# A change to a kernel

A Trainium2 kernel in raw Bass. Each change is traced through the code before it is run; then its result is given, and at the end why.

## The inputs

The reference program's inputs, by name, type and shape:

~~~text
L0_attn_x: float32 [2, 2048, 256]
L0_attn_qkv_w: float32 [768, 256]
L0_attn_qkv_b: float32 [768]
L0_attn_out_w: float32 [256, 256]
L0_attn_out_b: float32 [256]
L0_ffn_router_w0: float32 [256, 32]
L0_ffn_wg0: float32 [32, 256, 128]
L0_ffn_wu0: float32 [32, 256, 128]
L0_ffn_wd0: float32 [32, 128, 256]
L0_ffn_router_w1: float32 [256, 32]
L0_ffn_wg1: float32 [32, 256, 128]
L0_ffn_wu1: float32 [32, 256, 128]
L0_ffn_wd1: float32 [32, 128, 256]
L1_attn_Wq: float32 [256, 256]
L1_attn_Wk: float32 [256, 256]
L1_attn_Wv: float32 [256, 256]
L1_attn_Wb: float32 [256, 16]
L1_attn_Wg: float32 [256, 16]
L1_attn_Wo: float32 [256, 256]
L1_attn_bo: float32 [256]
L1_attn_ln1_g: float32 [256]
L1_attn_ln1_b: float32 [256]
L1_attn_ln2_g: float32 [256]
L1_attn_ln2_b: float32 [256]
L1_attn_w1: float32 [256, 1024]
L1_attn_b1: float32 [1024]
L1_attn_w2: float32 [1024, 256]
L1_attn_b2: float32 [256]
L1_ffn_norm_g: float32 [256]
L1_ffn_norm_b: float32 [256]
L1_ffn_slot_g: float32 [256]
L1_ffn_slot_b: float32 [256]
L1_ffn_scale: float32 [1]
L1_ffn_slot_embeds: float32 [16, 64, 256]
L1_ffn_Wg: float32 [16, 256, 512]
L1_ffn_bg: float32 [16, 512]
L1_ffn_Wu: float32 [16, 256, 512]
L1_ffn_bu: float32 [16, 512]
L1_ffn_Wd: float32 [16, 512, 256]
L1_ffn_bd: float32 [16, 256]
~~~

## The kernel

This version passes the check below. Parts that the changes do not touch are left out, as marked.

~~~python
from contextlib import ExitStack
import numpy as np
import concourse.bass as bass
from concourse import mybir
F32 = mybir.dt.float32
BF16 = mybir.dt.bfloat16
I32 = mybir.dt.int32
U32 = mybir.dt.uint32
ALU = mybir.AluOpType
ACT = mybir.ActivationFunctionType
X = mybir.AxisListType.X
P = 128
# ... lines 13 to 15 left out
S = 2048
T = B * S
NT = T // P
ST = S // P
# ... lines 20 to 29 left out
    def before(self, t, back=None):
        back = self.ahead if back is None else back
        return t * self.per + (self.ahead - back + 1) * self.per
class Transfers:
    def __init__(self, sems, per=1, soft=False):
        self.sems, self.per, self.primed, self.ring = sems, per, 0 if soft else 32, len(sems)
# ... lines 36 to 38 left out
    def at(self, t, p):
        step = 32 // self.ring
# ... lines 41 to 45 left out
    def before(self, t, p):
        step = 32 // self.ring
# ... lines 48 to 65 left out
class Semaphores:
# ... lines 67 to 72 left out
    def take(self, name, soft=False):
        if soft:
            return self.lasting.enter_context(self.nc.semaphore(name))
# ... lines 76 to 85 left out
class Phase:
    def __init__(self, nc, name, sems):
        self.nc, self.name, self.sems, self.ctx = nc, name, sems, ExitStack()
# ... lines 89 to 93 left out
    def sb(self, name, shape, dt=F32):
        return self.ctx.enter_context(self.nc.sbuf_tensor(f"{self.name}_{name}", shape, dt))
    def ps(self, name, shape, dt=F32):
        return self.ctx.enter_context(self.nc.psum_tensor(f"{self.name}_{name}", shape, dt))
# ... lines 98 to 118 left out
GP = GT * P
# ... lines 120 to 135 left out
def rope_tables():
# ... lines 137 to 141 left out
    both = np.stack([lay(cos), lay(sin)], axis=1)
# ... lines 143 to 289 left out
def phase_attention(nc, sems, qk_sb, v_sb, o_sb, ident, ident_bf, zeros, slots_x, slots_y, zeroed):
# ... lines 291 to 309 left out
    with Phase(nc, "att", sems) as ph:
# ... lines 311 to 385 left out
        def _(pool):
# ... lines 387 to 409 left out
            def split_keys(n, h, p):
# ... lines 411 to 424 left out
                pool.tensor_copy(ks[:, :, 1:6:4, :], ks[:, :, 0:1, :].to_broadcast([P, ST, 2, HD])).then_inc(split_k.sem, 1)
# ... lines 426 to 454 left out
            def step(n, h, p, j, left, first):
# ... lines 456 to 477 left out
        def _(pe):
# ... lines 479 to 505 left out
            def first_pass(n, p, i):
                tile, c = divmod(i, CH)
# ... lines 508 to 514 left out
            def score(n, p, j, q):
                chunk, group = divmod(j, GS)
# ... lines 517 to 523 left out
            def against_v(n, p, j):
                chunk, group = divmod(j, GS)
# ... lines 526 to 535 left out
            def step(n, h, p, j, left, first):
                c, g = divmod(j, GS)
# ... lines 538 to 546 left out
                if g == 1 and not (first and c == 0):
# ... lines 548 to 565 left out
                elif not first:
# ... lines 567 to 580 left out
            heads(step)(pe)
        @block.scalar
        def _(act):
# ... lines 584 to 600 left out
            def step(n, h, p, j, left, first):
                c, g = divmod(j, GS)
# ... lines 603 to 608 left out
                if g == 0 and not (first and c == 0):
# ... lines 610 to 625 left out
            heads(step)(act)
        @block.vector
        def _(v):
# ... lines 629 to 636 left out
            def reduce(n, p, i):
                tile, c = divmod(i, CH)
                v.wait_ge(max_scores.sem, max_scores.at(n, i + 1))
                v.tensor_reduce(maxes[:, p, tile, c:c + 1], ps_m[bank(p, i)][:, :], X, ALU.max).then_inc(reduced.sem, 1)
                if i % UI == UI - 1:
                    find_max(n, p, i // UI)
            def find_max(n, p, c):
                v.wait_ge(reduced.sem, reduced.at(n, (c + 1) * UI))
                v.wait_ge(max_split.sem, max_split.at(n, 4 * (c - 1)))
                v.tensor_reduce(neg_max[:, c % 2, :], maxes[:, p, c * WT:(c + 1) * WT, :], X, ALU.max,
                                negate=True).then_inc(max_found.sem, 1)
            def output(n, chunk):
                v.wait_ge(o_turned.sem, o_turned.at(n, chunk + 1))
                v.wait_ge(o_out.sem, o_out.at(n, 2 * chunk - 2))
                v.tensor_reduce(o_sum[:, chunk % 2, :, :],
                                ps_tro[:, :].rearrange("q (t g e) -> q t e g", t=WT, g=GK)[:, :, 0:HD + 1, :],
                                X, ALU.add).then_inc(o_summed.sem, 1)
            def step(n, h, p, j, left, first):
                c, g = divmod(j, GS)
# ... lines 656 to 658 left out
                if g == 1 and not (first and c == 0):
# ... lines 660 to 662 left out
            heads(step)(v)
            v.wait_ge(o_out.sem, o_out.at(2 * H - 1))
            v.reciprocal(sums[:, :, :], sums[:, :, :]).then_inc(divided, 1)
            v.wait_ge(divided, 1)
            out = o_sb[:, :, :].rearrange("q n (h d) -> q (n h) d", h=H)
            v.tensor_tensor(out, out, sums[:, :, :].rearrange("q n h -> q (n h)").unsqueeze(2).to_broadcast([P, NT * H, HD]),
                            ALU.mult).then_inc(divided, 1)
E = 32
G = 2
GE = G * E
TOPK = 2
HID = 128
SLOT_TILES = T * TOPK // P + E
SLOTS = SLOT_TILES * P
def phase_route(nc, sems, x, o_sb, out_w, out_b, routers, x1_sb, xn_sb, lg_sb, top_val, top_idx, ident):
    N = NT // GT
    with Phase(nc, "route", sems) as ph:
        w_in = ph.sb("w_in", [P, KD, D])
        w_t = ph.sb("w_t", [P, KD, D])
        r_w = ph.sb("r_w", [P, KD, GE])
# ... lines 683 to 698 left out
        ps_l = [ph.ps(f"ps_l{i}", [P, GT, 2 * GE]) for i in range(2)]
# ... lines 700 to 720 left out
        def _(sp):
# ... lines 722 to 724 left out
            for g, r in enumerate(routers):
                sp.dma_start(r_w[:, :, g * E:(g + 1) * E], r.rearrange("(k p) e -> p k e", p=P)).then_inc(consts_in, 16)
# ... lines 727 to 732 left out
        def _(pool):
# ... lines 734 to 738 left out
            def add_bias(t, p):
                pool.wait_ge(x_landed.sems[p], x_landed.at(t, p))
                pool.tensor_tensor(x_in[:, p, :, :], x_in[:, p, :, :], bias[:, :, :].to_broadcast([P, GT, D]), ALU.add).then_inc(x_b_ready.sem, 1)
# ... lines 742 to 746 left out
        def _(pe):
# ... lines 748 to 768 left out
            def route(t, p):
# ... lines 770 to 777 left out
                for i in range(GT):
                    for k in range(KD):
                        mm = pe.matmul(ps_l[p][:, i, 0:GE], turn_t[:, 1, k, i * P:(i + 1) * P], r_w[:, k, :], start=(k == 0), stop=(k == KD - 1))
# ... lines 781 to 783 left out
        def _(act):
# ... lines 785 to 799 left out
            def keep_x(t, p):
# ... lines 801 to 806 left out
                nc.scalar.copy(flat(xn_sb[:, bass.ds(t * GT, GT), :]), flat(xn[:, p, :, :])).then_inc(kept_xn.sem, 1)
            staged(act, N, fetch, keep_o, keep_x)
        @block.vector
        def _(v):
# ... lines 811 to 819 left out
            def top(t, p):
                v.wait_ge(routed.sem, routed.at(t))
                hold(v, gate)
                v.tensor_copy(lg_sb[:, bass.ds(t * GT, GT), :], ps_l[p][:, :, 0:GE]).then_inc(topped.sem, 1)
                v.wait_ge(topped.sem, topped.before(t, 1))
                hold(v, gate)
                for i in range(GT):
                    for g in range(G):
                        v.max(val8[:, i, g, :], ps_l[p][:, i, g * E:(g + 1) * E]).then_inc(topped.sem, 1)
                v.wait_ge(topped.sem, topped.at(t, 1 + G * GT))
                hold(v, gate)
                for i in range(GT):
                    for g in range(G):
                        v.max_index(idx8[:, i, g, :], val8[:, i, g, :], ps_l[p][:, i, g * E:(g + 1) * E]).then_inc(topped.sem, 1)
                v.wait_ge(topped.sem, topped.at(t, 1 + 2 * G * GT))
                hold(v, gate)
                v.tensor_copy(top_val[:, bass.ds(t * GT, GT), :, :].rearrange("q n g k -> q (n g) k"),
                              val8[:, :, :, 0:TOPK].rearrange("q n g k -> q (n g) k")).then_inc(topped.sem, 1)
# ... lines 838 to 844 stand in the diff
        iota_t = ph.sb("iota_t", [1, TE])
        idx_f = ph.sb("idx_f", [P, NT, G, TOPK])
# ... lines 847 to 858 stand in the diff
        tiles_i = ph.sb("tiles_i", [P, GE], I32)
        tiles_f = ph.sb("tiles_f", [P, GE])
        ones_f = ph.sb("ones_f", [P, E])
        ends = ph.sb("ends", [P, GE])
        starts = ph.sb("starts", [P, G, E])
        pos_f = ph.sb("pos_f", [P, NT, G, TOPK])
        past = ph.sb("past", [1, TE, E])
        count_f = ph.sb("count_f", [1, G, TE])
        ps_w = [ph.ps(f"ps_w{i}", [P, 512]) for i in range(NT * GE // 512)]
        ps_n = ph.ps("ps_n", [P, 512])
        made = ph.sem("made")
        step = ph.sem("step")
        exped = ph.sem("exped")
        counted = ph.sem("counted")
        n = {}
        block = ph.block()
        @block.vector
        def _(v):
            done = [0]
            def did(ins, name=None):
                ins.then_inc(step, 1)
                done[0] += 1
                if name:
                    n[name] = done[0]
            def settle():
# ... lines 884 to 892 stand in the diff
                                ALU.subtract))
            did(v.tensor_tensor(gap[:, :, :, :].rearrange("q t g k -> q (t g) k"),
                                top_val[:, :, :, :].rearrange("q t g k -> q (t g) k"),
                                top_val[:, :, :, 0:1].rearrange("q t g k -> q (t g) k").to_broadcast([P, NT * G, TOPK]),
                                ALU.subtract), "shifted")
            v.wait_ge(made, 6)
            for r in range(TOPK):
                did(v.tensor_tensor(hot[r][:, :, :, :].rearrange("q t g e -> q (t g) e"),
                                    top_idx[:, :, :, r:r + 1].rearrange("q t g k -> q (t g) k").to_broadcast([P, NT * G, E]),
                                    iota_e[:, :].unsqueeze(1).to_broadcast([P, NT * G, E]), ALU.is_equal))
# ... lines 903 to 928 stand in the diff
            did(v.tensor_copy(tiles_i[:, :], tiles_f[:, :]))
            settle()
            did(v.tensor_scalar(tiles_i[:, :], tiles_i[:, :], P.bit_length() - 1, None, ALU.logical_shift_right))
            settle()
            did(v.tensor_copy(tiles_f[:, :], tiles_i[:, :]))
            settle()
            for g in range(G):
                did(v.tensor_tensor_scan(ends[:, g * E:(g + 1) * E], ones_f[:, :], tiles_f[:, g * E:(g + 1) * E],
                                         0.0, ALU.mult, ALU.add))
            settle()
            did(v.tensor_tensor(starts[:, :, :].rearrange("q g e -> q (g e)"), ends[:, :], tiles_f[:, :], ALU.subtract))
# ... lines 940 to 945 stand in the diff
                                    iota_t[:, :].unsqueeze(2).to_broadcast([1, TE, E]), ALU.is_le))
                settle()
# ... lines 948 to 971 stand in the diff
            act.wait_ge(step, n["shifted"])
            nc.scalar.activation(work[:, :, :, :], work[:, :, :, :], ACT.Exp).then_inc(exped, 1)
            nc.scalar.activation(gap[:, :, :, :], gap[:, :, :, :], ACT.Exp).then_inc(exped, 1)
        @block.tensor
        def _(pe):
            pe.wait_ge(made, 6)
            pe.wait_ge(step, n["before"])
            pe.matmul(ps_n[:, 0:GE], ones[:, :], before[:, NT, :], start=True, stop=True).then_inc(counted, 1)
            NB = 512 // GE
            for i, ps in enumerate(ps_w):
                pe.matmul(ps[:, :], tri[:, :], both[:, i * NB:(i + 1) * NB, :].rearrange("q t e -> q (t e)"),
                          start=True, stop=False)
                mm = pe.matmul(ps[:, :], ones[:, :], before[:, i * NB:(i + 1) * NB, :].rearrange("q t e -> q (t e)"),
                               start=False, stop=True)
            mm.then_inc(counted, 1)
        @block.gpsimd
        def _(pool):
            pool.iota(iota_e[:, :], pattern=[[1, E]], base=0, channel_multiplier=0,
                      allow_small_or_imprecise_dtypes=True).then_inc(made, 1)
            pool.iota(iota_t[:, :], pattern=[[1, TE]], base=0, channel_multiplier=0,
                      allow_small_or_imprecise_dtypes=True).then_inc(made, 1)
            pool.memset(ones[:, :], 1.0).then_inc(made, 1)
            pool.memset(tri[:, :], 1.0).then_inc(made, 1)
            pool.wait_ge(made, 4)
# ... lines 996 to 1007 stand in the diff
    for n in range(rows // (2 * P)):
        sp.dma_start(view[n], zeros[:, 0:2 * D]).then_inc(zeroed, 16)
    for g in range(G):
        end = (g + 1) * (SLOTS + P)
        sp.dma_start(slots_y[end - P:end, :], zeros[:, 0:D]).then_inc(zeroed, 16)
ZEROINGS = G * (SLOTS + P) // (2 * P) + G
def load_gate_up(sp, w_gu, wg, wu, landed):
    for k in range(KD):
        for i, w in enumerate((wg, wu)):
            sp.dma_start(w_gu[:, k, :, i, :], w[:, k * P:(k + 1) * P, :].rearrange("e p h -> p e h")).then_inc(landed, 16)
CHUNK = 4
def phase_experts(nc, sems, g, w_gu, w_d, next_w_d, weights, next_down, w_landed, down_landed, xn_sb, pos, scattered,
                  slots_x, slots_y, tile_expert, ident):
    N = SLOT_TILES
    base = g * (SLOTS + P)
    with Phase(nc, f"experts{g}", sems) as ph:
# ... lines 1024 to 1034 left out
        chunk_landed = [ph.sem(f"chunk_landed{c}") for c in range(E // CHUNK if g else 0)]
# ... lines 1036 to 1048 left out
        def _(sp):
# ... lines 1050 to 1054 left out
            def load_chunk(c):
                own = slice(c * CHUNK, (c + 1) * CHUNK)
                for k in range(KD):
                    for i, w in enumerate((wg, wu)):
                        sp.dma_start(w_gu[:, k, own, i, :],
                                     w[own, k * P:(k + 1) * P, :].rearrange("e p h -> p e h")).then_inc(chunk_landed[c], 16)
            sp.wait_ge(scattered[g], 16 * SCATTERS)
            def load(t, p):
                sp.wait_ge(turned.sem, turned.at(t * GT - GT - 1))
                hold(sp, gate)
                sp.dma_start(xs[:, p * GT:(p + 1) * GT, :],
                             slots_x[bass.ds(t * GP + base, GP), :].rearrange("(n q) c -> q n c", q=P)).then_inc(x_landed.sems[p], 32)
                if g and isinstance(t, int) and t < 2:
                    for c in range(1) if t == 0 else range(1, E // CHUNK):
# ... lines 1069 to 1072 left out
                sp.dma_start(slots_y[bass.ds(t * GP + base, GP), :].rearrange("(n q) c -> q n c", q=P),
                             y[:, p * GT:(p + 1) * GT, :]).then_inc(stored.sems[p], 32)
            def idle(t, p):
                pass
            staged(sp, N // GT, load, idle, store)
            if not g:
                sp.wait_ge(scattered[1], 16 * SCATTERS)
                sp.dma_start(next_w_d[:, :, :], next_down.rearrange("e h d -> h e d")).then_inc(down_landed[1], 16)
            for t in (N // GT - 2, N // GT - 1):
                sp.wait_ge(stored.sems[t % 2], stored.at(t, t % 2))
        @block.gpsimd
# ... lines 1084 to 1090 stand in the diff
            for s in (turned, gated, h_turned, down):
                s.prime(pe)
            if not g:
                pe.wait_ge(w_landed, 16 * 2 * KD)
            pe.wait_ge(down_landed[g], 16)
            def expert(t):
                return pe.value_load(tile_expert[0:1, g, bass.ds(t, 1)], min_val=0, max_val=E - 1)
            def turn_x(t, p):
                pe.wait_ge(x_landed.sems[p // GT], x_landed.at_tile(t, p))
                for k in range(KD):
                    mm = pe.transpose(ps_t[p % 2][:, k * P:(k + 1) * P], xs[:, p, k * P:(k + 1) * P], ident[:, :])
                mm.then_inc(turned.sem, 1)
            def gate_up(t, p):
                e = expert(t)
                if g and isinstance(t, int) and t < E and t % CHUNK == 0:
# ... lines 1106 to 1121 left out
            staged(pe, N, turn_x, gate_up, turn_h, go_down, unroll=2 * GT, alone=E + 1 if g else None)
# ... lines 1123 to 1152 left out
def phase_combine(nc, sems, x1_sb, z_sb, weight, pos, slots_y, w_qkv, w_bg, ln_g, ln_b, proj, ident):
    HALVES = ((0, 512), (512, PW))
    N = NT // GT
    NY = G * TOPK
    with Phase(nc, "comb", sems) as ph:
# ... lines 1158 to 1207 left out
        def _(sp):
            stored.prime(sp)
            for i, w in enumerate(w_qkv):
                sp.dma_start(w_in[:, :, i * D:(i + 1) * D], w.rearrange("(k p) c -> p k c", p=P)).then_inc(consts_in, 16)
            for i, w in enumerate(w_bg):
# ... lines 1213 to 1226 left out
        def _(pool):
# ... lines 1228 to 1231 left out
            def fetch(t, tiles):
                p = t % 2
                pool.wait_ge(added.sem, added.before(t))
                for i in tiles:
                    for y in range(NY):
                        g, k = divmod(y, TOPK)
                        pool.indirect_dma_start(
                            out=y_in[:, p, i, y, :], out_offset=None, in_=slots_y,
                            in_offset=bass.IndirectOffsetOnAxis(ap=pos[:, t * GT + i, g, k:k + 1], axis=0)
# ... lines 1241 to 1260 left out
        def _(v):
# ... lines 1262 to 1264 left out
            for k in range(KD):
                v.tensor_scalar(w_s[:, k, :], w_in[:, k, :], g_col[:, k:k + 1], None, ALU.mult).then_inc(scaled, 1)
                v.tensor_copy(b_wide[:, k, :], b_col[:, k:k + 1].to_broadcast([P, P])).then_inc(scaled, 1)
# ... lines 1268 to 1291 left out
            def finish(t, p):
# ... lines 1293 to 1297 left out
                v.tensor_reduce(norm2[:, :], sq[:, :, :].rearrange("q n (h d) -> q (n h) d", h=H), X, ALU.add).then_inc(k_done.sem, 1)
# ... lines 1299 to 1301 left out
                v.reciprocal(inv_len[:, :], root0[:, :]).then_inc(k_done.sem, 1)
# ... lines 1303 to 1309 left out
                v.reciprocal(inv_len[:, :], length[:, :]).then_inc(k_done.sem, 1)
                v.wait_ge(k_done.sem, k_done.at(t, 7))
                k = pr[:, p, :, D:2 * D].rearrange("q n (h d) -> q n h d", h=H)
                v.tensor_tensor(k, k, inv_len[:, :].rearrange("q (n h) -> q n h", n=GT).unsqueeze(3).to_broadcast([P, GT, H, HD]),
# ... lines 1314 to 1342 left out
        def _(act):
            for s in (weights_at, kept, h_ready, root_k, sigmoid):
                s.prime(act)
            def fetch(t, p):
                act.wait_ge(added.sem, added.before(t))
                hold(act, gate)
                nc.scalar.copy(w_c[:, p, :], weight[:, bass.ds(t * GT, GT), :, :].rearrange("q n g k -> q (n g k)")).then_inc(weights_at.sem, 1)
            def keep(t, p):
# ... lines 1351 to 1355 left out
                nc.scalar.copy(flat(z_sb[:, bass.ds(t * GT, GT), :]), flat(z[:, p, :, :])).then_inc(kept.sem, 1)
# ... lines 1357 to 1372 left out
def phase_gram(nc, sems, proj, gram, factors, decay, gains, halves, ident):
    HC = P // 32
    with Phase(nc, "gram", sems) as ph:
# ... lines 1376 to 1430 left out
        def _(pool):
# ... lines 1432 to 1441 left out
            for r in range(2 * B):
# ... lines 1443 to 1451 left out
                for t in range(1, CL):
                    if t > 1:
                        pool.wait_ge(decays.sem, decays.at(r, 2 * (t - 1)))
                    pool.tensor_tensor(decay[:, r, 0:t, :, t], decay[:, r, 0:t, :, t - 1],
                                       g[:, p, :, t].unsqueeze(1).to_broadcast([P, t, HR]), ALU.mult).then_inc(decays.sem, 1)
                    pool.tensor_tensor(gains[:, r, t, :, 0:t], gains[:, r, t - 1, :, 0:t],
                                       g[:, p, :, t].unsqueeze(2).to_broadcast([P, HR, t]), ALU.mult).then_inc(decays.sem, 1)
# ... lines 1459 to 1514 left out
        def _(v):
            for s in (halved, selected):
                s.prime(v)
            v.tensor_reduce(by_block[:, :], ident[:, :].rearrange("q (n i) -> q n i", i=CL), X, ALU.add).then_inc(set_up, 1)
            v.wait_ge(set_up, 1)
            for e in range(2):
                v.tensor_reduce(halves[:, e:e + 1], by_block[:, e:CPT:2], X, ALU.add).then_inc(set_up, 1)
# ... lines 1522 to 1535 left out
def phase_lanes(nc, sems, gram, decay, gains, t_p):
    ROUNDS = 2 * B
    with Phase(nc, "lanes", sems) as ph:
# ... lines 1539 to 1573 left out
        def _(v):
# ... lines 1575 to 1581 left out
            for r in range(ROUNDS):
# ... lines 1583 to 1589 left out
                for t in range(1, CL):
# ... lines 1591 to 1595 left out
                    v.tensor_reduce(t_t[:, p, 0:t, :, t], terms, X, ALU.add, negate=True).then_inc(t_ts.sem, 1)
def phase_mix(nc, sems, proj, t_p, factors, halves, w_q, gam_col, u_o, k_end, ident):
    LOADS = 4
    HALF = H // 2
    with Phase(nc, "mix", sems) as ph:
# ... lines 1601 to 1637 left out
        def place(h):
# ... lines 1639 to 1674 left out
        def _(pool):
# ... lines 1676 to 1678 left out
            pool.tensor_copy(ends_wide[:, :, :, :], ends[:, :, :].unsqueeze(3).to_broadcast([P, B, H, HD])).then_inc(ends_wid, 1)
# ... lines 1680 to 1702 left out
        def _(pe):
# ... lines 1704 to 1711 left out
            def first(t, p):
# ... lines 1713 to 1743 left out
        def _(act):
            for s in (wide_t, wide_p, x_kept, w_q_kept):
                s.prime(act)
            def widen(p, places, done):
                for e in range(2):
                    nc.scalar.activation(wide[:, p % 2, places, e, :], tp_in[:, p, places, :], ACT.Copy, scale=halves[:, e:e + 1]).then_inc(done.sem, 1)
# ... lines 1750 to 1789 left out
def phase_chain(nc, sems, w_q, gam_col, halves, u_o, k_end, o_dram, ident):
    N = NCB // CB
    SETS = B * KD
    with Phase(nc, "chain", sems) as ph:
# ... lines 1794 to 1801 left out
        ps_w = ph.ps("ps_w", [P, 4, GP])
# ... lines 1803 to 1856 left out
        def _(pool):
# ... lines 1858 to 1861 left out
            def fetch(t, p):
# ... lines 1863 to 1865 left out
                for s in range(SETS):
# ... lines 1867 to 1869 left out
                    pool.tensor_tensor(fade[:, p, s, :, :], eye[:, :].unsqueeze(1).to_broadcast([P, CB, 32]),
                                       gam_col[:, half, own].unsqueeze(2).to_broadcast([P, CB, 32]), ALU.mult).then_inc(fetched.sem, 1)
# ... lines 1872 to 1909 left out
        def _(v):
            for s in us + states:
                s.prime(v)
            v.tensor_copy(own_half[:, :, :], halves[:, :].unsqueeze(2).to_broadcast([P, 2, HD])).then_inc(cleared, 1)
# ... lines 1914 to 1917 left out
            def chunks(t, p):
                v.wait_ge(u_landed.sems[p], u_landed.at(t, p))
                v.wait_ge(stored.sems[p], stored.before(t, p))
                for c in range(CB):
                    for b in range(B):
                        own = slice(64 * b, 64 * b + 64)
                        v.wait_ge(w_s[b].sem, w_s[b].at(t, c + 1))
                        v.tensor_tensor(u[own, p, c, :].rearrange("q (j x) -> q j x", j=4), u_in[own, p, c, :].rearrange("q (j x) -> q j x", j=4),
                                        ps_w[own, :, 0:32], ALU.subtract).then_inc(us[b].sem, 1)
# ... lines 1927 to 1934 left out
def phase_mlp(nc, sems, o_dram, x_sb, z_sb, wo, bo, ln_g, ln_b, w1, b1, w2, b2, norm_g, norm_b, ident):
    N = NT // GT
    with Phase(nc, "mlp", sems) as ph:
# ... lines 1938 to 2090 left out
        def _(v):
# ... lines 2092 to 2100 left out
            def first(t, p):
# ... lines 2102 to 2104 left out
                v.tensor_tensor(flat(y[:, p, :, :]), flat(ps_y[:, :, :]), flat(z_sb[:, bass.ds(t * GT, GT), :]), ALU.add).then_inc(ys.sem, 1)
                v.wait_ge(ys.sem, ys.at(t, 1))
                v.tensor_tensor(y[:, p, :, :], y[:, p, :, :], rows[:, 0:1, :].to_broadcast([P, GT, D]), ALU.add).then_inc(ys.sem, 1)
# ... lines 2108 to 2110 left out
            def last(t, p):
# ... lines 2112 to 2122 left out
        def _(pool):
# ... lines 2124 to 2133 left out
            def first(t, p):
# ... lines 2135 to 2140 left out
                pool.tensor_tensor(base[:, p, :, :], base[:, p, :, :], rows[:, 1:2, :].to_broadcast([P, GT, D]), ALU.add).then_inc(bases.sem, 1)
            def last(t, p):
# ... lines 2143 to 2145 left out
                pool.tensor_tensor(xn[:, p, :, :], xn[:, p, :, :], rows[:, 2:3, :].to_broadcast([P, GT, D]), ALU.mult).then_inc(affine.sem, 1)
                pool.wait_ge(affine.sem, affine.at(t, 1))
                hold(pool, gate)
                pool.tensor_tensor(z_sb[:, bass.ds(t * GT, GT), :], xn[:, p, :, :], rows[:, 3:4, :].to_broadcast([P, GT, D]), ALU.add).then_inc(affine.sem, 1)
# ... lines 2150 to 2152 left out
NS = SE * SPE
# ... lines 2154 to 2156 left out
def phase_soft_turn(nc, sems, xf_sb, xf_t, slot_embeds, slot_g, slot_b, scale, bg, bu, se_t, bias_cols, ident):
    N = NT // GT
    with Phase(nc, "sturn", sems) as ph:
# ... lines 2160 to 2170 left out
        ps = [ph.ps(f"ps{i}", [P, KD, GP]) for i in range(2)]
# ... lines 2172 to 2244 left out
        def _(pool):
# ... lines 2246 to 2253 left out
            for a in range(HALVES):
                pool.wait_ge(norm.sem, norm.at(a))
                pool.tensor_tensor(sn[:, a], sn[:, a], rows[:, 0:1, :].to_broadcast([P, GT, D]), ALU.mult).then_inc(affine.sem, 1)
                pool.wait_ge(affine.sem, affine.at(a, 1))
                pool.tensor_tensor(sn[:, a], sn[:, a], rows[:, 1:2, :].to_broadcast([P, GT, D]), ALU.add).then_inc(affine.sem, 1)
def spread_column(pe, out, wide, ident):
    return pe.matmul(out, wide, ident[:, :], start=True, stop=True)
def phase_slot_stats(nc, sems, xf_t, se_t, neg_max, inv_sum, logits_t, ident):
    TB = S // GP
    with Phase(nc, "sstat", sems) as ph:
# ... lines 2264 to 2268 left out
        total = ph.sb("total", [P, 2, 1])
        wide = ph.sb("wide", [P, 2, 2, P])
        ps = [ph.ps(f"ps{i}", [P, GP]) for i in range(TB)]
# ... lines 2272 to 2319 left out
        def _(pool):
# ... lines 2321 to 2326 left out
            def widen(t, p, b):
# ... lines 2328 to 2330 left out
                pool.tensor_copy(wide[:, p, 0, :], neg_col[:, p, :].to_broadcast([P, P])).then_inc(widened.sem, 1)
                pool.tensor_copy(wide[:, p, 1, :], inv_col[:, p, :].to_broadcast([P, P])).then_inc(widened.sem, 1)
            per_sequence(pool, fetch, idle, widen)
        @block.vector
        def _(v):
            for s in (maxima, inverted):
                s.prime(v)
            def find_max(t, p, b):
                v.wait_ge(kept.sem, kept.at(t))
                hold(v, gate)
                v.tensor_reduce(max_col[:, p, :], logit[:, p, :, :].rearrange("q i c -> q (i c)"), X, ALU.max).then_inc(maxima.sem, 1)
# ... lines 2342 to 2344 left out
            def invert(t, p, b):
                v.wait_ge(sums.sem, sums.at(t))
                v.reciprocal(inv_col[:, p, :], total[:, p, :]).then_inc(inverted.sem, 1)
            per_sequence(v, find_max, invert)
        @block.scalar
        def _(act):
# ... lines 2351 to 2357 left out
            def add_up(t, p, b):
# ... lines 2359 to 2364 left out
                nc.scalar.activation(tile, tile, ACT.Exp,
                                     bias=neg_col[:, p, :], accum_out=total[:, p, :]).then_inc(sums.sem, 1)
# ... lines 2367 to 2372 left out
def phase_dispatch(nc, sems, xf_sb, xf_t, se_t, neg_max, inv_sum, slots, token_neg_max, token_inv_sum):
    NB = NS // GP
    with Phase(nc, "disp", sems) as ph:
# ... lines 2376 to 2381 left out
        total = ph.sb("total", [P, 2, 1])
# ... lines 2383 to 2396 left out
        def per_sequence(eng, *stages):
            for b in range(B):
                staged(eng, ST, *[lambda t, p, s=s: s(t, p, b) for s in stages], first=b * ST)
# ... lines 2400 to 2414 left out
        def _(pe):
            for s in (logits, added):
                s.prime(pe)
            def multiply(t, p, b):
# ... lines 2419 to 2421 left out
                for n in range(NB):
# ... lines 2423 to 2426 left out
            def add(t, p, b):
                first, last = [isinstance(t, int) and t == b * ST + n for n in (0, ST - 1)]
                pe.wait_ge(xs_ready.sem, xs_ready.at(t))
                pe.wait_ge(exps.sem, exps.at(t))
                if first and b:
                    pe.wait_ge(slots_kept, KD * b)
                for k in range(KD):
                    for n in range(NB):
                        mm = pe.matmul(ps_s[:, k, n * GP:(n + 1) * GP], xs[:, p, k * P:(k + 1) * P],
                                       probs[:, p, n * GP:(n + 1) * GP], start=first, stop=last)
# ... lines 2437 to 2439 left out
        def _(v):
            for s in (shifts, maxima, inverted):
                s.prime(v)
            def shift(t, p, b):
# ... lines 2444 to 2446 left out
                v.tensor_reduce(max_col[:, p, :], ps_l[p][:, :], X, ALU.max).then_inc(maxima.sem, 1)
# ... lines 2448 to 2454 left out
            def invert(t, p, b):
                v.wait_ge(sums.sem, sums.at(t))
                hold(v, gate)
                v.reciprocal(token_inv_sum[:, bass.ds(t, 1)], total[:, p, :]).then_inc(inverted.sem, 1)
            for b in range(B):
                staged(v, ST, *[lambda t, p, s=s: s(t, p, b) for s in (shift, invert)], first=b * ST)
# ... lines 2461 to 2465 left out
        def _(act):
            for s in (exps, sums):
                s.prime(act)
            def exponent(t, p, b):
# ... lines 2470 to 2474 left out
                nc.scalar.activation(ps_l[p][:, :], ps_l[p][:, :], ACT.Exp, bias=neg_col[:, p, :],
                                     accum_out=total[:, p, :]).then_inc(sums.sem, 1)
# ... lines 2477 to 2483 left out
def phase_soft_experts(nc, sems, slots, bias_cols, buffers, weights, landed, bd, slots_out, logit, logits_t, logits_in):
    wg_sb, wu_sb, wd_sb = buffers
    with Phase(nc, "sexp", sems) as ph:
# ... lines 2487 to 2503 left out
        def _(sp):
# ... lines 2505 to 2508 left out
            for i in range(2):
                sp.dma_start(bd_sb[i * SPE:(i + 1) * SPE, :, :],
                             bd.rearrange("(j i) d -> i j d", i=2)[i:i + 1].to_broadcast([SPE, JT, D])).then_inc(bd_in, 16)
            staged(sp, SE - RING, load, first=RING, unroll=RING)
# ... lines 2513 to 2579 left out
def phase_soft_combine(nc, sems, x_sb, logit, logits_t, logits_in, slots_out, token_neg_max, token_inv_sum, out, ident):
# ... lines 2581 to 2583 left out
    with Phase(nc, "scomb", sems) as ph:
# ... lines 2585 to 2604 left out
        def per_sequence(eng, *stages):
            for b in range(B):
                staged(eng, N // B, *[lambda t, p, s=s: s(t, p, b) for s in stages], first=b * (N // B))
# ... lines 2608 to 2620 left out
        def _(pool):
            widened.prime(pool)
            def widen(t, p):
                pool.wait_ge(spread.sem, spread.before(t))
                hold(pool, gate)
                pool.tensor_copy(wide[:, p, :, :], token_neg_max[:, bass.ds(t * GT, GT)].unsqueeze(2).to_broadcast([P, GT, P])).then_inc(widened.sem, 1)
# ... lines 2627 to 2665 left out
        def _(v):
            for s in (shifts, summed):
                s.prime(v)
            def shift(t, p, b):
                v.wait_ge(row_kept.sem, row_kept.at(t))
                v.wait_ge(logits_in.sems[p], logits_in.at(t, p))
                for i in range(JP):
                    pair = logit[:, p, i * JG:(i + 1) * JG, :]
                    v.tensor_tensor(pair, pair, row[:, p:p + 1, :].to_broadcast([P, JG, GP]), ALU.add).then_inc(shifts.sem, 1)
# ... lines 2675 to 2683 left out
def two_layers(nc, t, out):
    scratch = {}
    for name, shape in (("slots_x", [G * (SLOTS + P), D]), ("slots_y", [G * (SLOTS + P), D]), ("proj", [T, PW]),
                        ("gram", [T, 2 * H * CL]), ("t_p", [T, 2, 2, LW]), ("factors", [T, 2, H]),
                        ("u_o", [T, 2, D]), ("k_end", [T, D]), ("delta_out", [T, D]), ("logits_t", [NT // GT, JT, P, GP])):
        scratch[name] = nc.dram_tensor(name, shape, F32, kind="Internal").ap()
    slots_x, slots_y, proj, gram, t_p, factors, u_o, k_end, delta_out, logits_t = scratch.values()
# ... lines 2691 to 2694 left out
    with ExitStack() as sems, ExitStack() as whole:
        def held(ctx, name, shape, dt=F32):
            return ctx.enter_context(nc.sbuf_tensor(name, shape, dt))
        set_up, zeroed = [sems.enter_context(nc.semaphore(n)) for n in ("set_up", "zeroed")]
        scattered = [sems.enter_context(nc.semaphore(f"scattered{g}")) for g in range(G)]
# ... lines 2700 to 2703 left out
        layer = sems.enter_context(Semaphores(nc, sems))
        with Phase(nc, "id", layer) as ph:
            identity(nc, ph, ident)
        z_sb = held(whole, "z_sb", [P, NT, D])
        with ExitStack() as ctx:
# ... lines 2709 to 2711 left out
            phase_qkv(nc, layer, x, t["L0_attn_qkv_w"], t["L0_attn_qkv_b"], t["rope"], qk_sb, v_sb, ident)
# ... lines 2713 to 2718 left out
            phase_attention(nc, layer, qk_sb, v_sb, z_sb, ident, ident_bf, zeros, slots_x, slots_y, zeroed)
        x_sb = held(whole, "x_sb", [P, NT, D])
        weight = held(whole, "weight", [P, NT, G, TOPK])
        pos = held(whole, "pos", [P, NT, G, TOPK], U32)
        tile_expert = held(whole, "tile_expert", [1, G, SLOT_TILES + 1], U32)
        with ExitStack() as ctx:
            w_gu = held(ctx, "w_gu", [P, KD, E, 2, HID])
            experts = [[t[f"L0_ffn_{n}{g}"] for n in ("wg", "wu", "wd")] for g in range(G)]
            with nc.Block() as block:
                @block.sync
                def _(sp):
                    load_gate_up(sp, w_gu, *experts[0][:2], w_landed)
            with ExitStack() as routed:
                lg_sb = held(routed, "lg_sb", [P, NT, GE])
                top_val = held(routed, "top_val", [P, NT, G, TOPK])
# ... lines 2734 to 2740 stand in the diff
                              slots_x, slots_y, tile_expert, ident)
        phase_combine(nc, layer, x_sb, z_sb, weight, pos, slots_y, attn1("Wq", "Wk", "Wv"), attn1("Wb", "Wg"),
                      *attn1("ln1_g", "ln1_b"), proj, ident)
        layer.clear()
        with ExitStack() as ctx:
            halves = held(ctx, "halves", [P, 2])
            with ExitStack() as lanes:
                decay = held(lanes, "decay", [P, 2 * B, CL, HR, CL])
                gains = held(lanes, "gains", [P, 2 * B, CL, HR, CL])
                phase_gram(nc, layer, proj, gram, factors, decay, gains, halves, ident)
                phase_lanes(nc, layer, gram, decay, gains, t_p)
            w_q = held(ctx, "w_q", [P, KD, NC, 2, CL])
            gam_col = held(ctx, "gam_col", [P, KD, NC])
            phase_mix(nc, layer, proj, t_p, factors, halves, w_q, gam_col, u_o, k_end, ident)
            layer.clear()
            phase_chain(nc, layer, w_q, gam_col, halves, u_o, k_end, delta_out, ident)
        phase_mlp(nc, layer, delta_out, x_sb, z_sb, *attn1("Wo", "bo", "ln2_g", "ln2_b", "w1", "b1", "w2", "b2"),
# ... lines 2758 to 2764 left out
        phase_soft_turn(nc, layer, z_sb, xf_t, soft["slot_embeds"], soft["slot_g"], soft["slot_b"], soft["scale"],
                        soft["bg"], soft["bu"], se_t, bias_cols[:, :, :, :], ident)
        with ExitStack() as ctx:
# ... lines 2768 to 2770 left out
            landed = Transfers([layer.take(f"soft_landed{p}") for p in range(RING)], 3, soft=True)
# ... lines 2772 to 2776 left out
            with ExitStack() as dispatching:
                neg_max = held(dispatching, "neg_max", [P, B * NS])
                inv_sum = held(dispatching, "inv_sum", [P, B * NS])
                phase_slot_stats(nc, layer, xf_t, se_t, neg_max, inv_sum, logits_t, ident)
                phase_dispatch(nc, layer, z_sb, xf_t, se_t, neg_max, inv_sum, slots, token_neg_max, token_inv_sum)
            logit = xf_t[:, :, :].rearrange("q p (j c) -> q p j c", j=JT)
            logits_in = Transfers([layer.take(f"logits_in{p}", soft=True) for p in range(2)], soft=True)
            slots_out = z_sb[:, 0:B * JT, :].rearrange("q (b j) d -> q b j d", b=B)
            phase_soft_experts(nc, layer, slots, bias_cols, buffers, weights, landed, soft["bd"], slots_out,
                               logit, logits_t, logits_in)
        phase_soft_combine(nc, layer, x_sb, logit, logits_t, logits_in, slots_out, token_neg_max, token_inv_sum, out, ident)
# ... lines 2788 to 2801 left out
~~~

## The check

Each version is built for the chip and then run in the instruction-level simulator with its race detector on. The run must end, and the outputs must be finite and agree with the reference within bounds. A version can fail by a data race, a semaphore race, a deadlock, NaN or inf, wrong values, a read of memory that it has not written, or a refusal by the build. The simulator fills memory that was never written with NaN and refuses most reads of bytes that still belong to an earlier tile.

## Change 1, to the kernel above

~~~diff
--- before.py
+++ after.py
@@ -838,7 +838,7 @@
                 v.tensor_copy(top_idx[:, bass.ds(t * GT, GT), :, :].rearrange("q n g k -> q (n g) k"),
                               idx8[:, :, :, 0:TOPK].rearrange("q n g k -> q (n g) k")).then_inc(topped.sem, 1)
             staged(v, N, normalise, top)
-def phase_slots(nc, sems, lg_sb, top_val, top_idx, weight, pos, tile_expert):
+def phase_slots(nc, sems, lg_sb, top_val, top_idx, weight, pos, tile_expert, xn_sb, slots_x, scattered):
     TE = SLOT_TILES + 1
     with Phase(nc, "slots", sems) as ph:
         iota_e = ph.sb("iota_e", [P, E])
@@ -847,12 +847,10 @@
         hot = [ph.sb(f"hot{r}", [P, NT, G, E]) for r in range(TOPK)]
         both = ph.sb("both", [P, NT, GE], BF16)
         before = ph.sb("before", [P, NT + 1, GE], BF16)
-        again = ph.sb("again", [P, GE * NT], BF16)
-        by_expert = ph.sb("by_expert", [P, GE * NT], BF16)
-        running = ph.sb("running", [P, GE * NT], BF16)
         tri = ph.sb("tri", [P, P], BF16)
         ones = ph.sb("ones", [P, P], BF16)
         work = ph.sb("work", [P, NT, G, E])
+        place = ph.sb("place", [P, NT, G, E])
         gap = ph.sb("gap", [P, NT, G, TOPK])
         total = ph.sb("total", [P, NT, G, 1])
         inverse = ph.sb("inverse", [P, NT, G, 1])
@@ -884,9 +882,6 @@
                 v.wait_ge(step, done[0])
             did(v.memset(before[:, 0, :], 0.0))
             did(v.memset(ones_f[:, :], 1.0))
-            did(v.memset(again[:, :], 1.0))
-            settle()
-            did(v.memset(again[:, :].rearrange("q (e t) -> q e t", t=NT)[:, :, 0:1], 0.0))
             did(v.tensor_tensor(work[:, :, :, :].rearrange("q t g e -> q (t g) e"),
                                 lg_sb[:, :, :].rearrange("q t (g e) -> q (t g) e", g=G),
                                 top_val[:, :, :, 0:1].rearrange("q t g k -> q (t g) k").to_broadcast([P, NT * G, E]),
@@ -903,26 +898,10 @@
             settle()
             did(v.tensor_tensor(both[:, :, :], hot[0][:, :, :, :].rearrange("q t g e -> q t (g e)"),
                                 hot[1][:, :, :, :].rearrange("q t g e -> q t (g e)"), ALU.add))
-            did(v.tensor_tensor(by_expert[:, :].rearrange("q (e t) -> q t e", t=NT), hot[0][:, :, :, :].rearrange("q t g e -> q t (g e)"),
-                                hot[1][:, :, :, :].rearrange("q t g e -> q t (g e)"), ALU.add))
-            settle()
-            did(v.tensor_tensor_scan(running[:, :], again[:, :], by_expert[:, :], 0.0, ALU.mult, ALU.add))
-            settle()
-            did(v.tensor_copy(before[:, 1:NT + 1, :], running[:, :].rearrange("q (e t) -> q t e", t=NT)), "before")
-            v.wait_ge(exped, 2)
-            did(v.tensor_reduce(total[:, :, :, :].rearrange("q t g a -> q (t g) a"),
-                                work[:, :, :, :].rearrange("q t g e -> q (t g) e"), X, ALU.add))
-            settle()
-            did(v.reciprocal(inverse[:, :, :, :].rearrange("q t g a -> q (t g) a"),
-                             total[:, :, :, :].rearrange("q t g a -> q (t g) a")))
-            settle()
-            did(v.tensor_scalar(inverse[:, :, :, :].rearrange("q t g a -> q (t g a)"),
-                                inverse[:, :, :, :].rearrange("q t g a -> q (t g a)"), 1.0 / G, None, ALU.mult))
-            settle()
-            did(v.tensor_tensor(weight[:, :, :, :].rearrange("q t g k -> q (t g) k"),
-                                gap[:, :, :, :].rearrange("q t g k -> q (t g) k"),
-                                inverse[:, :, :, :].rearrange("q t g a -> q (t g) a").to_broadcast([P, NT * G, TOPK]),
-                                ALU.mult))
+            for t in range(NT):
+                settle()
+                did(v.tensor_tensor(before[:, t + 1, :], before[:, t, :], both[:, t, :], ALU.add))
+            n["before"] = done[0]
             v.wait_ge(counted, 1)
             did(v.tensor_scalar(tiles_f[:, :], ps_n[:, 0:GE], 1.0, float(P - 1), ALU.max, ALU.add))
             settle()
@@ -940,6 +919,25 @@
             settle()
             for g in range(G):
                 did(v.tensor_scalar(starts[:, g, :], starts[:, g, :], float(P), float(g * (SLOTS + P)), ALU.mult, ALU.add))
+            settle()
+            NB = 512 // GE
+            v.wait_ge(counted, 2)
+            for i, ps in enumerate(ps_w):
+                did(v.tensor_tensor(place[:, i * NB:(i + 1) * NB, :, :].rearrange("q t g e -> q t (g e)"),
+                                    ps[:, :].rearrange("q (t e) -> q t e", t=NB),
+                                    starts[:, :, :].rearrange("q g e -> q (g e)").unsqueeze(1).to_broadcast([P, NB, GE]),
+                                    ALU.add))
+            settle()
+            for r in range(TOPK):
+                did(v.tensor_tensor(hot[r][:, :, :, :].rearrange("q t g e -> q (t g e)"),
+                                    hot[r][:, :, :, :].rearrange("q t g e -> q (t g e)"),
+                                    place[:, :, :, :].rearrange("q t g e -> q (t g e)"), ALU.mult))
+            settle()
+            for r in range(TOPK):
+                did(v.tensor_reduce(pos_f[:, :, :, r:r + 1].rearrange("q t g a -> q (t g) a"),
+                                    hot[r][:, :, :, :].rearrange("q t g e -> q (t g) e"), X, ALU.add))
+            settle()
+            did(v.tensor_copy(pos[:, :, :, :], pos_f[:, :, :, :]), "pos")
             for g in range(G):
                 settle()
                 did(v.tensor_tensor(past[:, :, :], ends[0:1, g * E:(g + 1) * E].unsqueeze(1).to_broadcast([1, TE, E]),
@@ -948,24 +946,20 @@
                 did(v.tensor_reduce(count_f[:, g, :], past[:, :, :], X, ALU.add))
             settle()
             did(v.tensor_scalar(tile_expert[:, :, :], count_f[:, :, :], float(E - 1), None, ALU.min))
-            NB = 512 // GE
-            v.wait_ge(counted, 2)
-            for i, ps in enumerate(ps_w):
-                did(v.tensor_tensor(work[:, i * NB:(i + 1) * NB, :, :].rearrange("q t g e -> q t (g e)"),
-                                    ps[:, :].rearrange("q (t e) -> q t e", t=NB),
-                                    starts[:, :, :].rearrange("q g e -> q (g e)").unsqueeze(1).to_broadcast([P, NB, GE]),
-                                    ALU.add))
+            v.wait_ge(exped, 2)
+            did(v.tensor_reduce(total[:, :, :, :].rearrange("q t g a -> q (t g) a"),
+                                work[:, :, :, :].rearrange("q t g e -> q (t g) e"), X, ALU.add))
             settle()
-            for r in range(TOPK):
-                did(v.tensor_tensor(hot[r][:, :, :, :].rearrange("q t g e -> q (t g e)"),
-                                    hot[r][:, :, :, :].rearrange("q t g e -> q (t g e)"),
-                                    work[:, :, :, :].rearrange("q t g e -> q (t g e)"), ALU.mult))
+            did(v.reciprocal(inverse[:, :, :, :].rearrange("q t g a -> q (t g) a"),
+                             total[:, :, :, :].rearrange("q t g a -> q (t g) a")))
             settle()
-            for r in range(TOPK):
-                did(v.tensor_reduce(pos_f[:, :, :, r:r + 1].rearrange("q t g a -> q (t g) a"),
-                                    hot[r][:, :, :, :].rearrange("q t g e -> q (t g) e"), X, ALU.add))
+            did(v.tensor_scalar(inverse[:, :, :, :].rearrange("q t g a -> q (t g a)"),
+                                inverse[:, :, :, :].rearrange("q t g a -> q (t g a)"), 1.0 / G, None, ALU.mult))
             settle()
-            did(v.tensor_copy(pos[:, :, :, :], pos_f[:, :, :, :]), "pos")
+            did(v.tensor_tensor(weight[:, :, :, :].rearrange("q t g k -> q (t g) k"),
+                                gap[:, :, :, :].rearrange("q t g k -> q (t g) k"),
+                                inverse[:, :, :, :].rearrange("q t g a -> q (t g) a").to_broadcast([P, NT * G, TOPK]),
+                                ALU.mult))
             settle()
         @block.scalar
         def _(act):
@@ -996,12 +990,15 @@
             pool.affine_select(out=tri[:, :], in_=tri[:, :], compare_op=ALU.is_gt, fill=0.0, base=0,
                                pattern=[[1, P]], channel_multiplier=-1).then_inc(made, 1)
             pool.nop().then_inc(made, 1)
-def scatter_tokens(pool, g, xn_sb, pos, slots_x, scattered):
-    for t in range(NT):
-        for r in range(TOPK):
-            pool.indirect_dma_start(out=slots_x, out_offset=bass.IndirectOffsetOnAxis(ap=pos[:, t, g, r:r + 1], axis=0),
-                                    in_=xn_sb[:, t, :], in_offset=None).then_inc(scattered, 16)
+            pool.wait_ge(step, n["pos"])
+            scatter_tokens(pool, 0, 0, SCATTERS_EARLY, xn_sb, pos, slots_x, scattered[0])
+def scatter_tokens(pool, g, first, last, xn_sb, pos, slots_x, scattered):
+    for i in range(first, last):
+        t, r = divmod(i, TOPK)
+        pool.indirect_dma_start(out=slots_x, out_offset=bass.IndirectOffsetOnAxis(ap=pos[:, t, g, r:r + 1], axis=0),
+                                in_=xn_sb[:, t, :], in_offset=None).then_inc(scattered, 16)
 SCATTERS = NT * TOPK
+SCATTERS_EARLY = 14
 def zero_slots(nc, sp, zeros, slots_x, slots_y, zeroed):
     rows = slots_x.shape[0]
     view = slots_x.rearrange("(n p r) c -> n p (r c)", p=P, r=2)
@@ -1084,7 +1081,7 @@
         def _(pool):
             if g == 0:
                 for to in range(G):
-                    scatter_tokens(pool, to, xn_sb, pos, slots_x, scattered[to])
+                    scatter_tokens(pool, to, 0 if to else SCATTERS_EARLY, SCATTERS, xn_sb, pos, slots_x, scattered[to])
                 pool.wait_ge(scattered[G - 1], 16 * SCATTERS)
         @block.tensor
         def _(pe):
@@ -2734,7 +2731,7 @@
                 top_idx = held(routed, "top_idx", [P, NT, G, TOPK])
                 phase_route(nc, layer, x, z_sb, t["L0_attn_out_w"], t["L0_attn_out_b"],
                             [t[f"L0_ffn_router_w{g}"] for g in range(G)], x_sb, z_sb, lg_sb, top_val, top_idx, ident)
-                phase_slots(nc, layer, lg_sb, top_val, top_idx, weight, pos, tile_expert)
+                phase_slots(nc, layer, lg_sb, top_val, top_idx, weight, pos, tile_expert, z_sb, slots_x, scattered)
             w_d = [held(ctx, "w_d", [P, E, D]), z_sb]
             for g in range(G):
                 phase_experts(nc, layer, g, w_gu, w_d[g], w_d[1], experts[g], experts[1][2], w_landed, down_landed, z_sb, pos, scattered,
~~~

### Trace

1. The hunks in order.
- `phase_slots` signature: adds `xn_sb`, `slots_x`, `scattered`.
- Buffers: `again`, `by_expert`, `running` go and `place` [P, NT, G, E] F32 comes.
- Vector start: the two memsets of `again` and one `settle()` go.
- Prefix sum: the scan and copy give way to 32 adds into `before`. The softmax tail (`total`, `inverse`, `weight`) leaves this place.
- Positions: the `ps_w` + `starts` work moves up, writes `place` instead of `work`, and ends in "pos" before `tile_expert`.
- The softmax tail now comes last, behind `v.wait_ge(exped, 2)`.
- Pool: waits for `step` at "pos", then issues scatters 0 to 13 of group 0. `scatter_tokens` takes a range.
- Experts pool: group 0 starts at 14, group 1 at 0.
- Main: the call passes `z_sb, slots_x, scattered`.

2. Space. T = 4096 gives NT = 32, and GE = 64. The removed buffers are three of 2048 BF16, 12288 bytes per partition. `place` is 32*2*32*4 = 8192 bytes. The phase shrinks by 4096 bytes. PSUM is unchanged: four `ps_w` banks and `ps_n`.

3. Does the removed `settle()` at the start leave a write unordered? It followed memsets of `before[:, 0, :]`, `ones_f` and `again`. The next instructions read `lg_sb` and `top_val` and write `work` and `gap`, none of them memset. The first `before` read comes after the `settle()` behind the `hot` operations and another at t = 0. Both cover the memsets. `ones_f` is read much later.

4. Prefix loop by hand.
- t = 0: `settle()` waits for `both` and the memset, then before[1] = before[0] + both[0].
- t = 15: `settle()` waits for before[15], and before[16] is written from it.
- t = 31: before[32] = before[31] + both[31], the index NT that `ps_n` needs. The tile has NT + 1 rows.

The old form scanned each expert with a reset at t = 0 and copied running[t] to before[t + 1], which is the same sum. Each entry is a count per partition of at most 32, since an expert gets at most one hit per token and group, so BF16 holds it exactly. These are SBUF operands on VectorE of equal shape [P, 64], which is legal.

5. Can `pe.wait_ge(step, n["before"])` pass early? `n["before"] = done[0]` is taken after add 31. Every earlier increment was settled before add 31 was issued, so only that add brings the value. Behind it stands `v.wait_ge(counted, 1)`, which needs the PE, and the PE needs only `made` 6 and this step. No cycle follows. Nothing writes `before` or `both` afterwards, so the PE reads stay undisturbed.

6. Count side. `ps_n` is read after `counted` 1 while the PE may write `ps_w`. These are different banks, which the Trainium skill's PSUM page allows. The `ps_w` reads come after `counted` 2, attached to the last matmul; matmuls complete in program order per the TensorE page. The vector engine is then the only party on those banks. NB = 512 // 64 = 8 and four trips cover tiles 0-7 up to 24-31.

7. Do the moved positions read settled data? `starts` gets its scale, then a new `settle()`. `place` is written by four operations and settled. `hot[r]` is multiplied in place, settled, reduced into `pos_f`, settled, and copied to `pos`. `both` was the other reader of `hot` and is long finished. `place` is fully written before its read. Each name has its writer.

8. Is `work` still right for the softmax? Act exponentiates `work` and `gap` after "shifted". Formerly positions overwrote `work` later; now `place` takes them. `total` reads `work` after `exped` 2, the reciprocal, the scale and `weight` follow with a `settle()` between each, and `gap` is complete at the same `exped` value. The end keeps a `settle()`, so `weight` and `tile_expert` are finished before the block ends.

9. Pool wait. The vector body is traced before the pool body, as the PE and Act uses of `n` show, so `n["pos"]` exists. The `pos` copy is issued after a settle, and the next vector operation after it is also behind `settle()`, the first line of the `for g` loop. So `step` at n["pos"] means exactly that `pos` landed. `made` still gets six increments before the new wait, so the vector and PE waits on 6 do not depend on it. No cycle.

10. Are the zeros in `slots_x` landed before scatter 0? A late zero would wipe a row. `zeroed` is passed only to `phase_attention`; neither `phase_route` nor `phase_experts` receives it. The old scatters had no wait for it in their pool body, and the printed main lines from after attention to the experts contain none. The existing wait must lie in or before the unprinted attention part, ahead of the new place too. The wait itself is left out.

11. Is `z_sb` complete? The last writer is Act's `kept_xn` copy in `phase_route`. The new wait does not include `exped`, so ordering comes from the end of the route block, whose code is unprinted. `phase_slots` puts new tensors on SBUF that route released, and its pool starts `iota` and `memset` there with no wait of its own, so the same boundary already has to order engines' route accesses. No printed line shows the copy escaping it. This is the residual doubt.

12. What if scatters were in flight past the phase end? They read `pos` and `z_sb` and write `slots_x`. `pos` and `z_sb` are held by `whole`, not by `routed` or the phase. `scattered` semaphores are entered on `sems`, outside the phase. `lg_sb` and the temporaries that get reused for `w_d` are not their operands. `w_gu` loads already cross blocks.

13. Totals. Group 0: 14 + (64 - 14) = 64 scatters, 1024 on `scattered[0]`, which SP awaits in full before loading `slots_x`. Index 13 is (t 6, r 1) and 14 is (7, 0), with no gap or repeat. Group 1 has 64. `z_sb` becomes `next_w_d` only after SP waited for `scattered[0]` and `scattered[1]` at 1024, so both readers are finished. Rows are distinct across scatters, so completion order among them does not matter. `SCATTERS_EARLY` is a module name defined before any call runs, and the argument lists match at both calls.

14. Pool neighbours. Before the scatters stand the `nop` and the wait. After them nothing in this phase writes `pos` or `z_sb`, and the later vector work writes `past`, `count_f`, `tile_expert`, `total`, `inverse` and `weight` only. Shared ports cost time, not order.

15. Weighing. No printed line yields a race, a cycle or a changed value. The riskiest new access is the early scatter into `slots_x` from `z_sb` through `pos`. `pool.wait_ge(step, n["pos"])` closes the index side, and `sp.wait_ge(scattered[g], 16 * SCATTERS)` closes the reader side. Doubt remains over the unprinted zeroing wait and phase boundary. The forecast is a pass.

Verdict before the run: it passes the check (chance of passing: 88 in 100).

### Result

The version passed the check. It also gave the right result on a Trainium2 chip.

## Why change 1 passed

A near version failed with a data race:

~~~text
RaceCondition: Single-core race (core 0)
READ(slots_starts) without proper synchronization with prior op WRITE(slots_starts) which is DVE instruction #2815, but this READ is only synchronized with DVE instructions through #2814.
Prior Instruction I-6960 : DVE TensorScalarPtr wait:S[slots_step]>=46 out=[dt.float32@slots_starts_set:[[64, 128], [1, 32]]] in=[dt.float32@slots_starts_set:[[64, 128], [1, 32]], 128, 0] op0=AluOpType.mult reverse0=False op1=AluOpType.add reverse1=False apply_transpose=False is_tensor_scalar_addr=False is_scalar_tensor_tensor=False is_tensor_tensor_scan=False negate_second_output=False  update:S[slots_step]++1
[cut]
~~~

From that version to this one:

~~~diff
--- before.py
+++ after.py
@@ -920,4 +920,5 @@
             for g in range(G):
                 did(v.tensor_scalar(starts[:, g, :], starts[:, g, :], float(P), float(g * (SLOTS + P)), ALU.mult, ALU.add))
+            settle()
             NB = 512 // GE
             v.wait_ge(counted, 2)
~~~

The easiest place to break is the moved position block. In the passing kernel, the adds that read `starts` stood behind the expert-count loop and its `settle()` calls, which covered the two scale-and-add writes of `starts`. The change puts the `place` adds directly behind those writes. The new `settle()` after them makes the vector engine wait until every counted operation has finished, so both halves of `starts` have landed.

The near version lacked only that line. Its message names the unsynchronised write: a multiply by 128 with 0 added on 32 elements, which is `starts[:, g, :]` for g = 0. It waits for step 46, which the code gives: 4 + 2 + 1 + 32 + 6 + 1, the last being the subtraction that makes `starts`. The reader is not named, but the code leaves only the `place` adds: the g = 1 scale-and-add touches the other half of `starts`, and no other printed instruction reads `starts`. `v.wait_ge(counted, 2)` does not help: only the PE raises `counted`, and the PE waited for `step` only up to n["before"], ahead of these writes.

The rule comes from the message and from the Trainium skill's VectorE page: issue order, DRAIN included, does not make a same-engine read-after-write safe without a semaphore. The near version on a chip: not run.

The trace in hindsight. The forecast was right. Step 7 decided it: "`starts` gets its scale, then a new `settle()`" is the line that the near version lacks. It did not say that the settles of the expert-count loop had covered this read before, and step 15 ranked the early scatter as riskier. The counts hold: 12288 - 8192 = 4096 bytes, 32 adds, six `made` increments, 14 + 50 = 64 scatters, 1024. Steps 10 and 11 rested on left-out lines, the zeroing wait and the end of the route block; the pass removes those doubts for the check, and the correct chip result agrees with it.

To carry over. When a block of vector work is moved up in raw Bass, find which semaphore wait stood between each of its operands' writers and its reads in the old order, and check that one on the same engine's increments still stands there. A wait on another engine's counter does not replace it, unless that engine had itself waited for the write before it raised the counter.
